# A change to a kernel

A Trainium2 kernel in raw Bass. Each change is traced through the code before it is run; then its result is given, and at the end why.

## The inputs

The reference program's inputs, by name, type and shape:

~~~text
x: float32 [32, 100, 256]
ctx_1024: float32 [32, 361, 256]
L0_attn_Wq_down: float32 [256, 1024]
L0_attn_Wk_down: float32 [256, 1024]
L0_attn_Wv_down: float32 [256, 1024]
L0_attn_Wq_up_c: float32 [64, 8]
L0_attn_Wq_up_e: float32 [64, 8]
L0_attn_Wk_up_c: float32 [64, 8]
L0_attn_Wk_up_e: float32 [64, 8]
L0_attn_Wv_up: float32 [64, 16]
L0_attn_Wc: float32 [256, 256]
L0_xattn_Wq: float32 [256, 256]
L0_xattn_bq: float32 [256]
L0_xattn_Wk: float32 [256, 256]
L0_xattn_bk: float32 [256]
L0_xattn_Wv: float32 [256, 256]
L0_xattn_bv: float32 [256]
L0_xattn_Wo: float32 [256, 256]
L0_xattn_bo: float32 [256]
L0_ffn_gate_w: float32 [64, 256]
L0_ffn_gate_b: float32 [64]
L0_ffn_w1: float32 [64, 176, 256]
L0_ffn_w2: float32 [64, 256, 176]
L0_ffn_w3: float32 [64, 176, 256]
L0_ffn_ws1: float32 [352, 256]
L0_ffn_ws2: float32 [256, 352]
L0_ffn_ws3: float32 [352, 256]
L1_attn_Wq: float32 [256, 256]
L1_attn_bq: float32 [256]
L1_attn_Wk: float32 [256, 256]
L1_attn_bk: float32 [256]
L1_attn_Wv: float32 [256, 256]
L1_attn_bv: float32 [256]
L1_attn_Wo: float32 [256, 256]
L1_attn_bo: float32 [256]
L1_xattn_Wqkv: float32 [768, 256]
L1_xattn_Wout: float32 [256, 256]
L1_xattn_b_out: float32 [256]
L1_xattn_Wgate: float32 [256, 256]
L1_xattn_b_gate: float32 [256]
L1_xattn_gamma: float32 [256]
L1_xattn_beta: float32 [256]
L1_ffn_norm1_w: float32 [256]
L1_ffn_w1: float32 [1024, 256]
L1_ffn_act_scale: float32 [1]
L1_ffn_act_bias: float32 [1]
L1_ffn_norm2_w: float32 [1024]
L1_ffn_w2: float32 [256, 1024]
~~~

## The kernel

This version passes the check below. Parts that the changes do not touch are left out, as marked.

~~~python
from contextlib import ExitStack
import numpy as np
import concourse.bass as bass
from concourse import mybir
F32 = mybir.dt.float32
F32R = mybir.dt.float32r
BF16 = mybir.dt.bfloat16
U32 = mybir.dt.uint32
ALU = mybir.AluOpType
ACT = mybir.ActivationFunctionType
AXIS_X = mybir.AxisListType.X
T = 100
D = 256
P = 128
KC = D // P
# ... lines 16 to 20 left out
LN_EPS = 1e-5
# ... lines 22 to 26 left out
    def before(i, u, j=0, steps=1):
# ... lines 28 to 37 left out
        self.eng, self.sem, self.i, self.per_iter, self.k = eng, sem, i, per_iter, 0
# ... lines 39 to 41 left out
    def wait(self, back=0):
# ... lines 43 to 51 left out
    def sb(self, name, shape, dt=F32):
        return self.ctx.enter_context(self.nc.sbuf_tensor(f"{self.stage}_{name}", shape, dt))
    def ps(self, name, shape, dt=F32):
        return self.ctx.enter_context(self.nc.psum_tensor(f"{self.stage}_{name}", shape, dt))
    def sem(self, name):
        self.semaphores.append(self.nc.alloc_semaphore(f"{self.stage}_{name}"))
        return self.semaphores[-1]
# ... lines 59 to 156 left out
class Norm:
# ... lines 158 to 163 left out
        self.mv = s.sb(tag + "mv", [rows, lots, 2])
        self.spare = s.sb(tag + "spare", [rows, 1])
        self.var = s.sb(tag + "var", [rows, lots])
        self.rstd = s.sb(tag + "rstd", [rows, lots])
        self.power = s.sb(tag + "power", [rows, lots])
        self.var_ready = s.sem(tag + "var_ready")
        self.rstd_ready = s.sem(tag + "rstd_ready")
        self.power_set = s.sem(tag + "power_set")
# ... lines 172 to 177 left out
    def steps_of(self, dve, links, i, sources, outs, out_ready):
        nc, mv = self.nc, self.mv
# ... lines 180 to 193 left out
def self_attention(nc, NB, x_in, x_out, w, later_weights):
    G = GROUPS
    E2 = DH // 2
    EXP_SCALE = float(DH) ** -0.5
    with ExitStack() as ctx:
# ... lines 199 to 237 left out
        const_ready, power_set = s.sem("const_ready"), s.sem("power_set")
# ... lines 239 to 242 left out
        qk_done, roped, copied, summed = (s.sem(n) for n in ("qk_done", "roped", "copied", "summed"))
        kq_turned, kqT_ready = s.sem("kq_turned"), s.sem("kqT_ready")
        scored, max_ready = s.sem("scored"), s.sem("max_ready")
# ... lines 246 to 255 left out
        with nc.Block() as block:
# ... lines 257 to 445 left out
            def _(act):
# ... lines 447 to 476 left out
                def exponential(b):
                    act.wait_ge(shifted, at(b, 1, 1))
                    act.wait_ge(av_done, at(later(b, -1), 1, 1))
                    nc.scalar.activation(prob[:].rearrange("p (h a) -> p h a", h=HPG), A[:T, :, 0:G * T], ACT.Exp,
                                         scale=EXP_SCALE).then_inc(exp_ready, 1)
# ... lines 482 to 547 left out
            def _(dve):
# ... lines 549 to 581 left out
                def add_residual(b):
# ... lines 583 to 594 left out
                    nc.vector.tensor_scalar(o_var[:], o_mv[:, 1:2], LN_EPS, None, ALU.add).then_inc(o_var_ready, 1)
                def finish(b):
# ... lines 597 to 599 left out
                    nc.vector.tensor_scalar(x_o[:, k, :], r[:], o_mv[:, 0:1], o_rstd[:], ALU.subtract, ALU.mult).then_inc(out_ready, 1)
# ... lines 601 to 612 left out
def cross_attention_strided(nc, NB, x_in, x_out, w, src_len, slot_rows, contrib, held):
# ... lines 614 to 623 left out
    with held.ctx:
# ... lines 625 to 651 left out
        mv = s.sb("mv", [T, 2, 2])
        var = s.sb("var", [T, 1])
        rstd = s.sb("rstd", [T, 2, 1])
        power = s.sb("power", [T, 1])
        ln_eps = s.sb("ln_eps", [T, 1])
# ... lines 657 to 659 left out
        S = s.ps("S", [P, LANES, 512])
# ... lines 661 to 663 left out
        zero_set, const_ready, power_set = (s.sem(n) for n in ("zero_set", "const_ready", "power_set"))
# ... lines 665 to 669 left out
        scored, first_max, max_ready, less_ready, prob_ready = (s.sem(n) for n in ("scored", "first_max", "max_ready", "less_ready", "prob_ready"))
        p_turned, pT_ready, av_done, rec_ready, y_ready = (s.sem(n) for n in ("p_turned", "pT_ready", "av_done", "rec_ready", "y_ready"))
        y_turned, yT_ready, o_done, xbo_ready, r_ready = (s.sem(n) for n in ("y_turned", "yT_ready", "o_done", "xbo_ready", "r_ready"))
        stats_ready, mv_ready, var_ready, rstd_ready, out_ready = (s.sem(n) for n in ("stats_ready", "mv_ready", "var_ready", "rstd_ready", "out_ready"))
# ... lines 674 to 684 left out
        with nc.Block() as block:
# ... lines 686 to 731 left out
            def _(pe):
# ... lines 733 to 737 left out
                def turn_rows(b):
                    k = b[1] % 2
                    pe.wait_ge(x_loaded[k], loads_of(b, 1))
# ... lines 741 to 746 left out
                def keys(b, g):
                    k = b[1] % 2
                    if g == 0:
                        pe.wait_ge(ctx_loaded[k], loads_of(b, 1))
# ... lines 751 to 842 left out
            def _(act):
# ... lines 844 to 847 left out
                def exponentials(b):
                    k = b[1] % 2
                    act.wait_ge(less_ready, at(b, 1, 1))
                    nc.scalar.activation(prob[:, k, :, 0:KPH - 1], prob[:, k, :, 0:KPH - 1], ACT.Exp, scale=SC)
                    nc.scalar.activation(prob[:, k, 0, KPH - 1:KPH], prob[:, k, 0, KPH - 1:KPH], ACT.Exp, scale=SC).then_inc(prob_ready, 1)
                def keys_out(b):
                    act.wait_ge(k_done, at(b, KC, 1))
                    act.wait_ge(scored, at(later(b, -1), 1, 1))
                    nc.scalar.activation(kT[:, 0].rearrange("p h s -> p (h s)"), K0[:, 0:NH * KPH], ACT.Identity, bias=bk[:, 0:1]).then_inc(k0_ready, 1)
                def y_out(b):
                    act.wait_ge(y_turned, at(b, 1, 1))
                    act.wait_ge(o_done, at(later(b, -1), 1, 1))
                    for g in range(KC):
                        last = nc.scalar.activation(yT[:, g, :], S[:, 2, g * T:(g + 1) * T], ACT.Identity, bias=bv[:, g:g + 1])
# ... lines 862 to 867 left out
                def queries_out(b):
                    act.wait_ge(q_done, at(b, 1, 1))
                    act.wait_ge(scored, at(later(b, -1), 1, 1))
                    for g in range(KC):
                        last = nc.scalar.activation(qT[:, g, :], QV[:, g * T:(g + 1) * T], ACT.Identity, bias=bq[:, g:g + 1])
# ... lines 873 to 895 left out
            def _(pool):
                for sem in (xbo_ready, rstd_ready):
                    pool.sem_inc(sem, LEAD)
                nc.gpsimd.memset(zero[:], 0.0).then_inc(zero_set, 1)
                nc.gpsimd.memset(ln_eps[:], LN_EPS)
                nc.gpsimd.memset(power[:], -0.5).then_inc(power_set, 1)
                nc.gpsimd.memset(prob[:], 0.0).then_inc(const_ready, 1)
                pool.wait_ge(power_set, 1)
                pool.wait_ge(w_in, W_ALL)
                def add_bias(b):
                    k = b[1] % 2
                    pool.wait_ge(res_loaded[k], loads_of(b, 1))
                    pool.wait_ge(r_ready, at(later(b, -2), 1, 1))
                    nc.gpsimd.tensor_tensor(x_bo[:, k, :], x_res[:, k, :], bo[:], ALU.add).then_inc(xbo_ready, 1)
                def root(b):
                    k = b[1] % 2
                    pool.wait_ge(var_ready, at(b, 1, 1))
                    pool.wait_ge(out_ready, at(later(b, -2), 1, 1))
                    nc.gpsimd.tensor_tensor(rstd[:, k, :], var[:], power[:], ALU.pow).then_inc(rstd_ready, 1)
# ... lines 915 to 921 left out
            def _(dve):
                for sem in (k1_ready, first_max, max_ready, less_ready, pT_ready, rec_ready, y_ready, r_ready, stats_ready, mv_ready, var_ready,
# ... lines 924 to 926 left out
                dve.wait_ge(power_set, 1)
                dve.wait_ge(w_in, W_ALL)
                def maxima(b):
# ... lines 930 to 933 left out
                    nc.vector.tensor_tensor(smax[:, 0, 0:1], smax[:, 0, 0:1], S[:T, 0, KPH - 1:KPH], ALU.max).then_inc(max_ready, 1)
                def less(b):
                    k = b[1] % 2
                    dve.wait_ge(max_ready, at(b, 1, 1))
                    dve.wait_ge(p_turned, at(later(b, -2), 1, 1))
                    nc.vector.tensor_tensor(of_lanes(k, 0, KPH - 1), scores(0, KPH - 1),
                                            smax[:].unsqueeze(3).to_broadcast([T, LANES, KC, KPH - 1]), ALU.subtract)
                    nc.vector.tensor_tensor(prob[:, k, 0, KPH - 1:KPH], S[:T, 0, KPH - 1:KPH], smax[:, 0, 0:1], ALU.subtract).then_inc(less_ready, 1)
# ... lines 942 to 949 left out
                def finish(b):
                    k = b[1] % 2
                    dve.wait_ge(rstd_ready, at(b, 1, 1))
                    dve.wait_ge(stored[k], 16 * (b[1] // 2) + 16 + b[0] * 16)
                    nc.vector.tensor_scalar(x_o[:, k, :], r[:, k, :], mv[:, k, 0:1], rstd[:, k, :], ALU.subtract, ALU.mult).then_inc(out_ready, 1)
# ... lines 955 to 960 left out
                def moments(b):
                    k = b[1] % 2
                    dve.wait_ge(r_ready, at(b, 1, 1))
                    dve.wait_ge(mv_ready, at(b, 1, 0))
                    nc.vector.bn_stats(stats[:], r[:, k, :]).then_inc(stats_ready, 1)
                    dve.wait_ge(stats_ready, at(b, 1, 1))
                    dve.wait_ge(out_ready, at(later(b, -2), 1, 1))
                    nc.vector.memset(spare[:], 0.0)
                    nc.vector.bn_aggr(mv[:, k, :], stats[:]).then_inc(mv_ready, 1)
                    dve.wait_ge(mv_ready, at(b, 1, 1))
                    dve.wait_ge(rstd_ready, at(b, 1, 0))
                    nc.vector.tensor_tensor(var[:], mv[:, k, 1:2], ln_eps[:], ALU.add).then_inc(var_ready, 1)
# ... lines 973 to 1007 left out
def route(nc, NB, x_in, w, slot_rows, xz, held, ffn):
    NT = NB * T // P
    M = FS // HC
    with held.ctx:
# ... lines 1012 to 1057 left out
        hot_ready, chosen_ready, counted, th_ready, h1_ready, hT_ready = (s.sem(n) for n in (
            "hot_ready", "chosen_ready", "counted", "th_ready", "h1_ready", "hT_ready"))
# ... lines 1060 to 1072 left out
        with nc.Block() as block:
            @block.sync
            def _(sp):
# ... lines 1076 to 1079 left out
                def again(b):
                    k = b[1] % 2
                    sp.wait_ge(scattered[k], loads_of(later(b, -2), TOPK))
# ... lines 1083 to 1102 left out
            def _(pe):
# ... lines 1104 to 1108 left out
                def turn_rows(b):
                    k = b[1] % 2
                    pe.wait_ge(x_loaded[k], loads_of(b, 1))
# ... lines 1112 to 1159 left out
            def _(act):
                for sem in (xT_ready, e_ready, th_ready):
# ... lines 1162 to 1167 left out
                def exponentials(b):
# ... lines 1169 to 1172 left out
                    nc.scalar.activation(e[:, k, :], GL[:, 0:EXPERTS], ACT.Exp, bias=nmax[:], accum_out=esum[:]).then_inc(e_ready, 1)
                def gates(b):
# ... lines 1175 to 1177 left out
                    nc.scalar.activation(th[:], H1[k][:HC, :], ACT.Tanh, scale=0.5).then_inc(th_ready, 1)
# ... lines 1179 to 1186 left out
            def _(pool):
                nc.gpsimd.memset(ones[:], 1.0).then_inc(ones_set, 1)
                pool.wait_ge(pad_set, 1)
                def scatter(b):
                    k = b[1] % 2
                    pool.wait_ge(routes_ready, at(b, 1, 1))
                    pool.wait_ge(again_loaded[k], loads_of(b, 2))
# ... lines 1194 to 1204 left out
            def _(dve):
# ... lines 1206 to 1253 left out
                def gate_hidden(b):
                    k = b[1] % 2
                    dve.wait_ge(th_ready, at(b, 1, 1))
# ... lines 1257 to 1289 left out
                def routes(b):
                    k = b[1] % 2
                    dve.wait_ge(slot_w_ready, at(b, 1, 1))
                    dve.wait_ge(scattered[k], loads_of(later(b, -2), TOPK))
# ... lines 1294 to 1296 left out
                def add_rows(b):
                    k = b[1] % 2
                    dve.wait_ge(z_done, at(b, 1, 1))
                    dve.wait_ge(again_loaded[k], loads_of(b, 2))
                    dve.wait_ge(z_stored[k], loads_of(later(b, -2), 1))
# ... lines 1302 to 1337 left out
                def ternary_weights():
# ... lines 1339 to 1352 left out
                    nc.vector.tensor_scalar(w1[:], w1[:], ROUND, 1.0, ALU.subtract, ALU.min).then_inc(ternary, 1)
                    nc.vector.tensor_scalar(w2[:], w2[:], ROUND, 1.0, ALU.subtract, ALU.min).then_inc(ternary, 1)
# ... lines 1355 to 1359 left out
def experts(nc, NB, w, slot_rows, contrib, held):
    with held.ctx:
        s, U = held.s, held.s.U
        done, before = counts(U)
# ... lines 1364 to 1383 left out
        xT_ready, th_ready, y_ready = s.sem("xT_ready"), s.sem("th_ready"), s.sem("y_ready")
# ... lines 1385 to 1387 left out
        with nc.Block() as block:
# ... lines 1389 to 1447 left out
            def _(act):
                for sem in (xT_ready, th_ready, y_ready):
                    act.sem_inc(sem, U)
                def body(i, first):
# ... lines 1452 to 1454 left out
                    for u in range(U):
                        act.wait_ge(up_done, done(i, u))
                        nc.scalar.activation(th[:, u, :], B[u][:, 0:FE], ACT.Tanh, scale=0.5).then_inc(th_ready, 1)
                    for u in range(U):
# ... lines 1459 to 1462 left out
                        nc.scalar.activation(y[:, u, :], B[u][:, 0:D], ACT.Copy, scale=sums[:, u, 0:1]).then_inc(y_ready, 1)
# ... lines 1464 to 1467 left out
            def _(dve):
# ... lines 1469 to 1496 left out
                def body(i, first):
                    read_records(i)
                    for u in range(U):
                        dve.wait_ge(th_ready, done(i, u))
# ... lines 1501 to 1512 left out
def linear_attention(nc, NB, xz, contrib, x_out, held):
    EPS = 1e-6
# ... lines 1515 to 1517 left out
    with held.ctx:
# ... lines 1519 to 1558 left out
        ln_eps = s.sb("ln_eps", [T, 4])
        flow_eps = s.sb("flow_eps", [P, 2 * KC * 2])
        minus = s.sb("minus", [T, 4])
        nmean = s.sb("nmean", [T, 4])
        shift = s.sb("shift", [T, 4])
        stats = s.sb("stats", [T, 4, 6])
        mv = s.sb("mv", [T, 4, 2])
        var = s.sb("var", [T, 4])
        rstd = s.sb("rstd", [T, 4])
# ... lines 1568 to 1570 left out
        ones_set, power_set, half_set = (s.sem(n) for n in ("ones_set", "power_set", "half_set"))
        xz_loaded, rows_loaded, stored = ([s.sem(f"{n}{k}") for k in range(2)] for n in ("xz_loaded", "rows_loaded", "stored"))
        halved, sixth_ready, third_ready, added = (s.sem(n) for n in ("halved", "sixth_ready", "third_ready", "added"))
        stats_ready, mv_ready, var_ready, rstd_ready = (s.sem(n) for n in ("stats_ready", "mv_ready", "var_ready", "rstd_ready"))
        x3_ready, kept, nmean_ready, shift_ready, x_turned, xT_ready = (s.sem(n) for n in ("x3_ready", "kept", "nmean_ready", "shift_ready", "x_turned", "xT_ready"))
        qk_done, th_ready, qk_ready, qke_ready = (s.sem(n) for n in ("qk_done", "th_ready", "qk_ready", "qke_ready"))
# ... lines 1577 to 1593 left out
        with nc.Block() as block:
# ... lines 1595 to 1622 left out
            def _(pool):
                for sem in (nmean_ready, rstd_ready, shift_ready):
# ... lines 1625 to 1629 left out
                nc.gpsimd.memset(ln_eps[:], LN_EPS)
                nc.gpsimd.memset(flow_eps[:], EPS)
                nc.gpsimd.memset(power[:], -0.5).then_inc(power_set, 1)
                pool.wait_ge(power_set, 1)
                def add_halves(b):
                    k = b[1] % 2
                    pool.wait_ge(rows_loaded[k], loads_of(b, 1))
                    nc.gpsimd.tensor_tensor(rows[:, k, :, 0:3, :], rows[:, k, :, 0:3, :], rows[:, k, :, 3:6, :], ALU.add).then_inc(halved, 1)
                def add_rows(b):
                    k = b[1] % 2
                    pool.wait_ge(halved, at(b, 1, 1))
                    pool.wait_ge(xz_loaded[k], loads_of(b, 1))
# ... lines 1642 to 1646 left out
                def roots(b, has):
                    four = slice(0 if has(2) else 2, 4 if has(-3) else 2)
                    pool.wait_ge(var_ready, at(b, 1, 1))
                    pool.wait_ge(shift_ready, at(later(b, -1), 1, 1))
                    nc.gpsimd.tensor_tensor(nmean[:, four], mv[:, four, 0], minus[:, four], ALU.mult).then_inc(nmean_ready, 1)
# ... lines 1652 to 1655 left out
                    nc.gpsimd.tensor_tensor(rstd[:, four], var[:, four], power[:, four], ALU.pow).then_inc(rstd_ready, 1)
                    pool.wait_ge(nmean_ready, at(b, 1, 1))
                    pool.wait_ge(rstd_ready, at(b, 1, 1))
                    nc.gpsimd.tensor_tensor(shift[:, four], nmean[:, four], rstd[:, four], ALU.mult).then_inc(shift_ready, 1)
# ... lines 1660 to 1667 left out
            def _(pe):
                for sem, per in ((x_turned, 1), (qk_done, KC), (v_done, 1), (qk_turned, 2), (den_done, 1), (ab_done, 1), (cons_done, 1),
                                 (esummed, 1), (kv_done, 1), (attended, 1), (y_turned, 1), (o_done, 1)):
                    pe.sem_inc(sem, per * LEAD)
# ... lines 1672 to 1682 left out
                def project(b, j):
                    half = j // 2
                    if j == 0:
                        pe.wait_ge(xT_ready, at(b, 1, 1))
                        pe.wait_ge(th_ready, at(later(b, -1), 2 * KC, 2 * KC))
# ... lines 1688 to 1772 left out
                def project_out(b):
                    pe.wait_ge(yT_ready, at(b, 1, 1))
                    pe.wait_ge(r_ready, at(later(b, -1), 1, 1))
                    if b[1] + 2 < NU:
                        pe.wait_ge(th_ready, at(later(b, 2), 2 * KC, 2 * KC))
# ... lines 1778 to 1815 left out
            def _(act):
                for sem, per in ((x3_ready, 1), (xT_ready, 1), (th_ready, 2 * KC), (qk_ready, 1), (qke_ready, 1), (tok_ready, 2), (ecs_ready, 1),
                                 (yT_ready, 1), (out_ready, 1), (alloc_ready, 1), (raised, 1)):
                    act.sem_inc(sem, per * LEAD)
                act.wait_ge(half_set, 1)
                def normalise(b):
                    k = b[1] % 2
                    act.wait_ge(shift_ready, at(later(b, -2), 1, 1))
                    act.wait_ge(x_turned, at(later(b, -2), 1, 1))
                    act.wait_ge(kept, at(later(b, -2), 1, 1))
                    for two in range(2):
                        last = nc.scalar.activation(x_3[:, k, two, :], acc[:, k, two, :], ACT.Identity, scale=rstd[:, two:two + 1],
                                                    bias=shift[:, two:two + 1])
                    last.then_inc(x3_ready, 1)
                def finish(b):
                    k = b[1] % 2
                    act.wait_ge(shift_ready, at(later(b, 3), 1, 1))
                    act.wait_ge(stored[k], 16 * (b[1] // 2) + 16 + b[0] * 16)
                    for two in range(2):
                        last = nc.scalar.activation(x_o[:, k, two, :], r[:, k, two, :], ACT.Identity, scale=rstd[:, 2 + two:3 + two],
                                                    bias=shift[:, 2 + two:3 + two])
# ... lines 1837 to 1841 left out
                def gates(b):
                    act.wait_ge(qk_ready, at(later(b, -1), 1, 1))
                    act.wait_ge(qke_ready, at(later(b, -1), 1, 1))
                    for j in range(2 * KC):
                        if j % 2 == 0:
                            act.wait_ge(qk_done, at(b, KC, j // 2 + 1))
                        nc.scalar.activation(th[:, j, :], X[1 + j // 2][:, (j % 2) * W2T:(j % 2 + 1) * W2T], ACT.Tanh,
                                             scale=0.5, bias=b_half[:, j:j + 1]).then_inc(th_ready, 1)
                def gates_e(b):
                    k = b[1] % 2
                    act.wait_ge(th_ready, at(b, 2 * KC, 2 * KC))
                    act.wait_ge(cons_done, at(later(b, -2), 1, 1))
                    act.wait_ge(attended, at(later(b, -2), 1, 1))
                    nc.scalar.activation(qk[:, k].rearrange("p j t -> p (j t)"), th[:].rearrange("p j t -> p (j t)"), ACT.Copy,
                                         scale=0.5, bias=0.5).then_inc(qk_ready, 1)
                    nc.scalar.activation(qke[:, k].rearrange("p j t -> p (j t)"), th[:].rearrange("p j t -> p (j t)"), ACT.Copy,
                                         scale=0.5, bias=0.5 + EPS).then_inc(qke_ready, 1)
# ... lines 1859 to 1865 left out
                def allocate(b):
# ... lines 1867 to 1869 left out
                    nc.scalar.activation(alloc[:], sink, ACT.Tanh, scale=0.5).then_inc(alloc_ready, 1)
                    act.wait_ge(comp_ready, at(later(b, -1), 1, 1))
                    nc.scalar.activation(wide(ecs[:]), wide(clipped[:]), ACT.Exp).then_inc(ecs_ready, 1)
                def raise_allocation(b):
                    act.wait_ge(alloc_ready, at(b, 1, 1))
                    nc.scalar.activation(wide(alloc[:]), wide(alloc[:]), ACT.Copy, bias=1.0).then_inc(raised, 1)
# ... lines 1876 to 1879 left out
                def body(b, has):
# ... lines 1881 to 1894 left out
                    if has(2):
                        normalise(later(b, 2))
# ... lines 1897 to 1900 left out
            def _(dve):
                for sem, per in ((kept, 1), (v_ready, 1), (summed, 1), (sums_ready, 1), (wt1_ready, 1),
                                 (inv_ready, 1), (wt2_ready, 1), (clip_ready, 1), (rec_ready, 1), (comp_ready, 1), (vc_ready, 1),
                                 (kv_ready, 1), (g_ready, 1), (y_ready, 1), (r_ready, 1)):
                    dve.sem_inc(sem, per * LEAD)
                for sem, per in ((stats_ready, 1), (mv_ready, 1), (var_ready, 1)):
                    dve.sem_inc(sem, per * (LEAD - 2))
                def moments(b, has):
# ... lines 1909 to 1916 left out
                    dve.wait_ge(shift_ready, at(later(b, -1), 1, 1))
                    for n, src in lots:
                        last = nc.vector.bn_stats(stats[:, n, :], src)
                    last.then_inc(stats_ready, 1)
                    dve.wait_ge(stats_ready, at(b, 1, 1))
                    nc.vector.memset(spare[:], 0.0)
                    for n, src in lots:
                        last = nc.vector.bn_aggr(mv[:, n, :], stats[:, n, :])
                    last.then_inc(mv_ready, 1)
                    dve.wait_ge(mv_ready, at(b, 1, 1))
                    four = slice(lots[0][0], lots[-1][0] + 1)
                    nc.vector.tensor_tensor(var[:, four], mv[:, four, 1], ln_eps[:, four], ALU.add).then_inc(var_ready, 1)
# ... lines 1929 to 2031 left out
                def begin(b, has):
                    if b[1] == FIRST:
                        dve.wait_ge(power_set, 1)
# ... lines 2035 to 2041 left out
def cross_attention(nc, NB, x_in, x_out, w, src_len, held):
    NCH = 3
    STEP = (src_len - 1) // NCH
    ROWS = STEP + 1
    assert STEP * NCH + 1 == src_len and ROWS <= P
    G = GROUPS
    LOTS = NCH + 1
    WIDE = src_len + ROWS
    H2 = DH // 2
    EXP_SCALE = float(DH) ** -0.5
    with held.ctx:
# ... lines 2053 to 2069 left out
        rows_t = s.sb("rows_t", [ROWS, 2, LOTS, D])
        rows_n = s.sb("rows_n", [ROWS, 2, LOTS, D])
        rows_T = s.sb("rows_T", [P, 2, KC, WIDE])
        k_c = s.sb("k_c", [ROWS, LOTS, D])
        k_s = s.sb("k_s", [ROWS, LOTS, D])
        kq = s.sb("kq", [ROWS, 2, LOTS, HEADS, 32])
        kqT = s.sb("kqT", [P, 2, G, WIDE])
        q2T = s.sb("q2T", [P, G, T])
        v1 = s.sb("v1", [ROWS, 2, NCH, HEADS, 32])
        prob = s.sb("prob", [ROWS, NCH, HEADS * T])
# ... lines 2080 to 2086 left out
        dg = s.sb("dg", [T, 2 * D])
        th = s.sb("th", [T, D])
        dif = s.sb("dif", [T, D])
        r = s.sb("r", [T, D])
        x_o = s.sb("x_o", [T, 2, D])
        stats = s.sb("stats", [ROWS, LOTS, 6])
# ... lines 2093 to 2098 stand in the diff
        o_var = s.sb("o_var", [T, 1])
        o_rstd = s.sb("o_rstd", [T, 1])
        spare = s.sb("spare", [T, 1])
        A = s.ps("A", [P, 4, 512])
        C = [s.ps(f"C{k}", [P, 512]) for k in range(3)]
        CA = s.ps("CA", [P, 512])
        w_in = held.w_in
        padded, v_set, cleared, power_set = (s.sem(n) for n in ("padded", "v_set", "cleared", "power_set"))
        fused, fused_sb, wide_ready = s.sem("fused_in_psum"), s.sem("fused_in_sbuf"), s.sem("wide_ready")
# ... lines 2108 to 2114 stand in the diff
        scored, max_ready = s.sem("scored"), s.sem("max_ready")
        q2_turned, q2_ready = s.sem("q2_turned"), s.sem("q2_ready")
        shifted, exp_ready = s.sem("shifted"), s.sem("exp_ready")
        biased, last_biased = s.sem("biased"), s.sem("last_biased")
        v_done, v_ready = s.sem("v_done"), s.sem("v_ready")
        av_done, oT_ready = s.sem("av_done"), s.sem("oT_ready")
        y_turned, rec_ready, y_ready = s.sem("y_turned"), s.sem("rec_ready"), s.sem("y_ready")
        yT_turned, yT_ready, o_done = s.sem("yT_turned"), s.sem("yT_ready"), s.sem("o_done")
        less_ready, dg_ready, th_ready, dif_ready, r_ready = (s.sem(n) for n in ("less_ready", "dg_ready", "th_ready", "dif_ready", "r_ready"))
# ... lines 2124 to 2129 left out
        with nc.Block() as block:
            @block.sync
            def _(sp):
# ... lines 2133 to 2135 left out
                def rows(b):
                    k = b[1] % 2
                    sp.wait_ge(normed, at(b, 1, -1))
                    n_ = b[0] * 2 + b[1]
                    sp.dma_start(rows_t[0:T, k, NCH, :], x_in[n_]).then_inc(loaded[k], 16)
                    for c in range(NCH):
                        sp.dma_start(rows_t[:, k, c, :], w["ctx"][n_, c * STEP:c * STEP + ROWS, :]).then_inc(loaded[k], 16)
# ... lines 2143 to 2163 left out
            def _(pe):
                for sem, per in ((turned, KC), (projected, 2), (kq_turned, G), (scored, G), (q2_turned, 1), (shifted, NCH), (v_done, 2),
                                 (av_done, NCH), (y_turned, 1), (yT_turned, 1), (o_done, 1)):
                    pe.sem_inc(sem, per * LEAD)
# ... lines 2168 to 2176 left out
                def turn_rows(b):
                    k = b[1] % 2
                    pe.wait_ge(normed, at(b, 1, 1))
                    for c in range(KC):
# ... lines 2181 to 2184 left out
                        for n in range(LOTS):
                            o = n * STEP if n < NCH else src_len
                            last = nc.tensor.transpose(C[1 + c][:, o:o + ROWS], rows_n[:, k, n, c * P:(c + 1) * P], ident[:ROWS, :ROWS])
                        last.then_inc(turned, 1)
                def project(bank, o, b, n, wm):
                    k = b[1] % 2
                    a = n * STEP if n < NCH else src_len
                    for c in range(KC):
                        last = nc.tensor.matmul(bank[:ROWS, o:o + D], rows_T[:, k, c, a:a + ROWS], wm[:, c, :], start=(c == 0), stop=(c == KC - 1))
# ... lines 2194 to 2204 left out
                def values_first(b, keys_between):
                    if keys_between:
                        pe.wait_ge(roped, at(later(b, 1), 2, 1))
# ... lines 2208 to 2211 left out
                def values_last(b, keys_between):
                    if keys_between:
                        pe.wait_ge(roped, at(later(b, 1), 2, 2))
# ... lines 2215 to 2217 left out
                def turn_kq(b, j):
# ... lines 2219 to 2226 left out
                    for n in range(LOTS):
                        o = n * STEP if n < NCH else src_len
                        last = nc.tensor.transpose(C[j % 2][:, o:o + ROWS], kq[:, k, n, 4 * j:4 * j + 4, :].rearrange("p h d -> p (h d)"),
                                                   ident[:ROWS, :ROWS])
                    last.then_inc(kq_turned, 1)
                def score(b, j, turned_between):
                    k = b[1] % 2
                    pe.wait_ge(kqT_ready, at(b, G, j + 1))
                    if j == 0:
                        pe.wait_ge(max_ready, at(later(b, -1), G, G))
                    elif turned_between:
                        pe.wait_ge(exp_ready, at(later(b, -1), NCH, j))
                    else:
                        pe.wait_ge(max_ready, at(b, G, j))
# ... lines 2241 to 2245 left out
                def turn_queries(b, keys_between):
                    k = b[1] % 2
                    pe.wait_ge(max_ready, at(b, G, G))
# ... lines 2249 to 2256 left out
                def score_turned(b, n, scores_between):
# ... lines 2258 to 2260 left out
                    if scores_between:
                        pe.wait_ge(max_ready, at(later(b, 1), G, n + 1))
                    else:
                        pe.wait_ge(exp_ready, at(b, NCH, n))
                    for j in range(G):
                        for h in range(HPG):
                            rows = slice(32 * h, 32 * h + DH + 1)
                            last = nc.tensor.matmul(A[:ROWS, h, j * T:(j + 1) * T], kqT[rows, k, j, n * STEP:n * STEP + ROWS], q2T[rows, j, :],
                                                    start=True, stop=True)
                    last.then_inc(shifted, 1)
                def attend(b, n):
# ... lines 2272 to 2274 left out
                    else:
                        pe.wait_ge(last_biased, at(b, 1, 1))
# ... lines 2277 to 2279 left out
                    rows = ROWS if n == NCH - 1 else STEP
# ... lines 2281 to 2345 left out
                    if has(0):
                        attend(b, 1)
                    if has(2):
                        for j in range(1, G):
                            turn_kq(later(b, 2), j)
                periods(pe, NB, FIRST, LAST, REACH, body)
# ... lines 2352 to 2358 stand in the diff
                act.wait_ge(v_set, 1)
                def queries_out(b):
                    act.wait_ge(q2_turned, at(b, 1, 1))
                    act.wait_ge(shifted, at(later(b, -1), NCH, NCH))
                    nc.scalar.activation(q2T[:].rearrange("p g t -> p (g t)"), C[0][:, 0:G * T], ACT.Copy).then_inc(q2_ready, 1)
                def rows_out(b):
                    k = b[1] % 2
                    act.wait_ge(v_done, at(later(b, -2), 2, 2))
                    for c in range(KC):
                        act.wait_ge(turned, at(b, KC, c + 1))
                        nc.scalar.activation(rows_T[:, k, c, :], C[1 + c][:, 0:WIDE], ACT.Identity,
                                             scale=gamma[:, c:c + 1], bias=beta[:, c:c + 1]).then_inc(rowsT_ready, 1)
                def attended_out(b):
# ... lines 2372 to 2377 stand in the diff
                    nc.scalar.activation(prob[:, n, :].rearrange("p (h a) -> p h a", h=HPG), A[:ROWS, :, 0:G * T], ACT.Exp,
                                         scale=EXP_SCALE).then_inc(exp_ready, 1)
                def values_first(b):
                    k = b[1] % 2
                    act.wait_ge(v_done, at(b, 2, 1))
                    act.wait_ge(av_done, at(later(b, -2), NCH, NCH))
                    nc.scalar.activation(v1[:, k, 0:2, :, 0:DH].rearrange("p n h d -> p (n h) d"),
                                         C[0][:ROWS, :].rearrange("p (a d) -> p a d", d=DH), ACT.Copy).then_inc(v_ready, 1)
                def values_last(b):
                    k = b[1] % 2
                    act.wait_ge(v_done, at(b, 2, 2))
                    nc.scalar.activation(v1[:, k, 2, :, 0:DH], C[1][:ROWS, 0:D].rearrange("p (a d) -> p a d", d=DH), ACT.Copy).then_inc(v_ready, 1)
# ... lines 2390 to 2393 left out
                def gate(b):
                    act.wait_ge(dg_ready, at(b, 1, 1))
                    act.wait_ge(dif_ready, at(later(b, -1), 1, 1))
                    nc.scalar.activation(th[:], dg[:, D:2 * D], ACT.Tanh, scale=0.5).then_inc(th_ready, 1)
# ... lines 2398 to 2402 left out
                def body(b, has):
# ... lines 2404 to 2408 left out
                        attended_out(later(b, -1))
                    if has(0):
                        exponential(b, 0)
                        exponential(b, 1)
                    if has(1):
# ... lines 2414 to 2419 stand in the diff
                        values_last(later(b, 1))
                    if has(2):
                        kq_out(later(b, 2), 0)
                    if has(-1):
                        gate(later(b, -1))
# ... lines 2425 to 2435 stand in the diff
                pool.wait_ge(cleared, 2)
                def apply_bias(b, n):
                    pool.wait_ge(exp_ready, at(b, NCH, n + 1))
                    chunk = prob[:, n, :].rearrange("p (h t) -> p h t", t=T)
                    nc.gpsimd.tensor_tensor(chunk, chunk, exp_bias[:, n, :].unsqueeze(1).to_broadcast([ROWS, HEADS, T]),
                                            ALU.mult).then_inc(biased, 1)
                def finish_rope(b):
                    k = b[1] % 2
                    pool.wait_ge(roped, at(b, 2, 2))
# ... lines 2445 to 2449 left out
                    nc.gpsimd.tensor_tensor(out[:, :, 0:H2], plain[:, :, 0, :], cross[:, :, 1, :], ALU.subtract)
                    nc.gpsimd.tensor_tensor(out[:, :, H2:DH], plain[:, :, 1, :], cross[:, :, 0, :], ALU.add).then_inc(summed, 1)
                def raise_power(b):
                    pool.wait_ge(var_ready, at(b, 1, 1))
                    pool.wait_ge(normed, at(later(b, -1), 1, 1))
                    nc.gpsimd.tensor_tensor(rstd[:], var[:], power[:], ALU.pow).then_inc(rstd_ready, 1)
# ... lines 2456 to 2459 left out
                def residual(b):
                    k = b[1] % 2
                    pool.wait_ge(res_loaded[k], loads_of(b, 1))
                    pool.wait_ge(r_ready, at(later(b, -2), 1, 1))
                    nc.gpsimd.tensor_tensor(less[:, k, 0:D], bo[:], x_res[:, k, :], ALU.subtract)
# ... lines 2465 to 2474 left out
                    if has(0):
                        apply_bias(b, 1)
                        residual(b)
                raise_power((0, 0))
                pool.wait_ge(w_in, W_ALL)
# ... lines 2480 to 2486 stand in the diff
                nc.vector.memset(rows_t[:, :, NCH, :], 0.0).then_inc(padded, 1)
                dve.wait_ge(w_in, W_ALL)
                nc.vector.tensor_copy(bo_wide[:], bo_col[:].unsqueeze(2).to_broadcast([P, KC, T])).then_inc(wide_ready, 1)
                nc.vector.memset(kq[:], 0.0).then_inc(cleared, 1)
                dve.wait_ge(cleared, 1)
# ... lines 2492 to 2498 left out
                def moments(b):
                    k = b[1] % 2
                    dve.wait_ge(loaded[k], loads_of(b, LOTS))
                    for n in range(LOTS):
                        last = nc.vector.bn_stats(stats[:, n, :], rows_t[:, k, n, :])
                    last.then_inc(stats_ready, 1)
                    dve.wait_ge(stats_ready, at(b, 1, 1))
                    nc.vector.memset(spare[:], 0.0)
                    for n in range(LOTS):
                        last = nc.vector.bn_aggr(mv[:, n, :], stats[:, n, :])
# ... lines 2509 to 2523 stand in the diff
                        dve.wait_ge(summed, at(later(b, -1), 1, 1))
                    two = slice(2 * half, 2 * half + 2)
                    src = C[half][:ROWS, :].rearrange("p (n a d) -> p n a d", n=2, d=H2)
                    for dst, table in ((k_c, cos), (k_s, sin)):
                        last = nc.vector.tensor_tensor(dst[:, two, :].rearrange("p n (a d) -> p n a d", d=H2), src,
                                                       table[:, two, :].unsqueeze(2).to_broadcast([ROWS, 2, 2 * HEADS, H2]), ALU.mult)
                    last.then_inc(roped, 1)
                def maxima(b, j):
# ... lines 2532 to 2535 left out
                    nc.vector.tensor_reduce(kq[:T, k, NCH, 4 * j:4 * j + 4, DH:DH + 1].rearrange("p h o -> p (h o)"), A[:T, :, 0:src_len],
                                            axis=AXIS_X, op=ALU.max).then_inc(max_ready, 1)
                def apply_bias(b):
# ... lines 2539 to 2541 left out
                    nc.vector.tensor_tensor(chunk, chunk, exp_bias[:, n, :].unsqueeze(1).to_broadcast([ROWS, HEADS, T]),
                                            ALU.mult).then_inc(last_biased, 1)
# ... lines 2544 to 2551 left out
                def differ(b):
# ... lines 2553 to 2555 left out
                    dve.wait_ge(th_ready, at(later(b, -1), 1, 1))
                    dve.wait_ge(dif_ready, at(later(b, -1), 1, 1))
                    nc.vector.tensor_tensor(dg[:], C[2][:T, :], less[:, k, :], ALU.add).then_inc(dg_ready, 1)
                def mix(b):
                    k = b[1] % 2
                    dve.wait_ge(th_ready, at(b, 1, 1))
# ... lines 2562 to 2571 left out
                    nc.vector.tensor_scalar(o_var[:], o_mv[:, 1:2], LN_EPS, None, ALU.add).then_inc(o_var_ready, 1)
                def finish(b):
# ... lines 2574 to 2576 left out
                    nc.vector.tensor_scalar(x_o[:, k, :], r[:], o_mv[:, 0:1], o_rstd[:], ALU.subtract, ALU.mult).then_inc(out_ready, 1)
                def body(b, has):
# ... lines 2579 to 2588 left out
                    if has(2):
                        rope(later(b, 2), 1)
                    if has(3):
                        moments(later(b, 3))
                    if has(-2):
                        finish(later(b, -2))
# ... lines 2595 to 2609 stand in the diff
    F = 1024
    FC = F // P
    EPS_N, EPS_Q = 1e-8, 1e-5
    NT = NB * T // P
    assert NT * P == NB * T
    with held.ctx:
# ... lines 2616 to 2656 left out
        power_set, const_ready = s.sem("power_set"), s.sem("const_ready")
# ... lines 2658 to 2673 left out
        with nc.Block() as block:
# ... lines 2675 to 2702 left out
            def _(pool):
# ... lines 2704 to 2708 left out
                nc.gpsimd.memset(eps[:, 2:3], LN_EPS).then_inc(power_set, 1)
                pool.wait_ge(power_set, 1)
# ... lines 2711 to 2794 left out
            def _(act):
                for sem in (x_squared, relu_done, h_squared, h_summed, h_ready, xiT_ready, hiT_ready):
                    act.sem_inc(sem, LEAD)
                def square_x(b, slot):
                    k = b[1] % 2
                    act.wait_ge(x_loaded[k], loads_of(b, 1))
                    act.wait_ge(x_squared, at(b, 1, 0))
                    nc.scalar.activation(sq_x[:], x_t[:, k, :], ACT.Square, scale=1.0 / D ** 0.5,
# ... lines 2803 to 2807 left out
                def relu(b, slot):
# ... lines 2809 to 2812 left out
                    nc.scalar.activation(h[:, k, :], H[k][:], ACT.Relu, scale=backw[:, slot, 1:2]).then_inc(relu_done, 1)
# ... lines 2814 to 2817 left out
                def sum_h(b, slot):
# ... lines 2819 to 2821 left out
                    nc.scalar.activation(sq_h[:], h[:, k, :], ACT.Square, scale=a_root[:, 0:1], bias=a_root[:, 1:2],
                                         accum_out=ss[:, slot, 0:1]).then_inc(h_summed, 1)
                def scale_h(b):
                    k = b[1] % 2
                    act.wait_ge(h_summed, at(b, 1, 1))
                    nc.scalar.activation(h[:, k, :], h[:, k, :], ACT.Identity, scale=a_s[:, 0:1], bias=a_s[:, 1:2]).then_inc(h_ready, 1)
# ... lines 2828 to 2850 left out
            def _(dve):
# ... lines 2852 to 2863 left out
                def norm_x(b, slot):
                    k = b[1] % 2
                    dve.wait_ge(x_loaded[k], loads_of(b, 1))
# ... lines 2867 to 2885 left out
                def finish(b):
# ... lines 2887 to 2889 left out
                    nc.vector.tensor_scalar(x_o[:, k, :], r[:], o_mv[:, 0:1], o_rstd[:], ALU.subtract, ALU.mult).then_inc(out_ready, 1)
# ... lines 2891 to 2896 left out
                def whole_h(b):
                    dve.wait_ge(h_scaled, at(b, 1, 1))
                    dve.wait_ge(h_turned, at(b, 1, 0))
                    nc.vector.tensor_scalar(hi[:], hn[:], ROUND, 127.0, ALU.subtract, ALU.min).then_inc(hi_ready, 1)
                def whole_x(b):
                    dve.wait_ge(x_scaled, at(b, 1, 1))
                    dve.wait_ge(x_turned, at(b, 1, 0))
                    nc.vector.tensor_scalar(xi[:], xn[:], ROUND, 127.0, ALU.subtract, ALU.min).then_inc(xi_ready, 1)
                def residual(b, slot):
                    k = b[1] % 2
                    dve.wait_ge(y_done, at(b, 1, 1))
                    dve.wait_ge(res_loaded[k], loads_of(b, 1))
# ... lines 2909 to 2946 left out
def at(b, per, nth):
    i, off = b
    return i * (2 * per) + ((off + LEAD) * per + nth)
def later(b, d):
    return (b[0], b[1] + d)
def loads_of(b, dmas):
    i, off = b
    return i * (16 * dmas) + 16 * dmas * (off // 2 + 1)
def periods(eng, NB, first, last, reach, body, lo=2):
# ... lines 2956 to 3000 left out
def position_bias(lq, lkv, length=128):
    pos = np.arange(length, dtype=np.float32)
    dist = np.abs(pos[None, :] - pos[:, None])
    bias = (np.exp(-dist * np.float32(0.1)) - dist * np.float32(0.05)).astype(np.float64)
    return (resize_matrix(length, lq).T.astype(np.float64) @ bias @ resize_matrix(length, lkv).astype(np.float64)).astype(np.float32)
def shape_constants(src_len, batch):
# ... lines 3007 to 3017 left out
    bias = position_bias(T, src_len)
    c["exp_bias_xa"] = np.exp(np.stack([bias[:, a:a + step + 1].T for a in first[:3]], 1).astype(np.float64)).astype(np.float32)
# ... lines 3020 to 3085 left out
~~~

## The check

Each version is built for the chip and then run in the instruction-level simulator with its race detector on. The run must end, and the outputs must be finite and agree with the reference within bounds. A version can fail by a data race, a semaphore race, a deadlock, NaN or inf, wrong values, a read of memory that it has not written, or a refusal by the build. The simulator fills memory that was never written with NaN and refuses most reads of bytes that still belong to an earlier tile.

## Change 1, to the kernel above

~~~diff
--- before.py
+++ after.py
@@ -2093,6 +2093,10 @@
         mv = s.sb("mv", [ROWS, LOTS, 2])
         var = s.sb("var", [ROWS, LOTS])
         rstd = s.sb("rstd", [ROWS, LOTS])
+        nmean = s.sb("nmean", [ROWS, LOTS])
+        shift = s.sb("shift", [ROWS, LOTS])
+        nothing = s.sb("nothing", [ROWS, LOTS])
+        ln_eps = s.sb("ln_eps", [ROWS, LOTS])
         power = s.sb("power", [ROWS, LOTS])
         o_stats = s.sb("o_stats", [T, 6])
         o_mv = s.sb("o_mv", [T, 2])
@@ -2108,7 +2112,8 @@
         loaded = [s.sem(f"loaded{k}") for k in range(2)]
         res_loaded = [s.sem(f"res_loaded{k}") for k in range(2)]
         stored = [s.sem(f"stored{k}") for k in range(2)]
-        stats_ready, mv_ready, var_ready, rstd_ready, normed = (s.sem(n) for n in ("stats_ready", "mv_ready", "var_ready", "rstd_ready", "normed"))
+        stats_ready, mv_ready, var_ready, rstd_ready, shift_ready, normed = (s.sem(n) for n in (
+            "stats_ready", "mv_ready", "var_ready", "rstd_ready", "shift_ready", "normed"))
         turned, rowsT_ready = s.sem("turned"), s.sem("rowsT_ready")
         projected, roped, summed = s.sem("projected"), s.sem("roped"), s.sem("summed")
         kq_turned, kqT_ready = s.sem("kq_turned"), s.sem("kqT_ready")
@@ -2352,7 +2357,7 @@
             @block.scalar
             def _(act):
                 for sem, per in ((rowsT_ready, KC), (kqT_ready, G), (q2_ready, 1), (exp_ready, NCH), (v_ready, 2), (oT_ready, 1), (yT_ready, 1),
-                                 (th_ready, 1)):
+                                 (th_ready, 1), (normed, 1)):
                     act.sem_inc(sem, per * LEAD)
                 act.wait_ge(w_in, W_ALL)
                 act.wait_ge(cleared, 2)
@@ -2372,6 +2377,15 @@
                     act.wait_ge(av_done, at(b, NCH, NCH))
                     act.wait_ge(y_turned, at(later(b, -1), 1, 1))
                     nc.scalar.activation(oT[:].rearrange("p g t -> p (g t)"), CA[:, 0:G * T], ACT.Copy).then_inc(oT_ready, 1)
+                def normalise(b):
+                    k = b[1] % 2
+                    act.wait_ge(loaded[k], loads_of(b, LOTS))
+                    act.wait_ge(shift_ready, at(b, 1, 1))
+                    act.wait_ge(turned, at(later(b, -2), KC, KC))
+                    for n in range(LOTS):
+                        last = nc.scalar.activation(rows_n[:, k, n, :], rows_t[:, k, n, :], ACT.Identity, scale=rstd[:, n:n + 1],
+                                                    bias=shift[:, n:n + 1])
+                    last.then_inc(normed, 1)
                 def exponential(b, n):
                     act.wait_ge(shifted, at(b, NCH, n + 1))
                     act.wait_ge(av_done, at(later(b, -1), NCH, n + 1))
@@ -2414,6 +2428,8 @@
                         values_first(later(b, 1))
                     if has(-1):
                         y_out(later(b, -1))
+                    if has(3):
+                        normalise(later(b, 3))
                     if has(0):
                         exponential(b, 2)
                     if has(1):
@@ -2425,11 +2441,14 @@
                     if has(2):
                         for j in range(1, G):
                             kq_out(later(b, 2), j)
+                normalise((0, 0))
                 periods(act, NB, FIRST, LAST, REACH, body)
             @block.gpsimd
             def _(pool):
                 for sem, per in ((rstd_ready, 1), (summed, 1), (biased, NCH - 1), (less_ready, 1), (o_rstd_ready, 1)):
                     pool.sem_inc(sem, per * LEAD)
+                nc.gpsimd.memset(nothing[:], 0.0)
+                nc.gpsimd.memset(ln_eps[:], LN_EPS)
                 nc.gpsimd.memset(power[:], -0.5).then_inc(power_set, 1)
                 nc.gpsimd.memset(v1[:], 1.0).then_inc(v_set, 1)
                 pool.wait_ge(power_set, 1)
@@ -2480,7 +2499,7 @@
                 periods(pool, NB, FIRST, LAST, REACH, body)
             @block.vector
             def _(dve):
-                for sem, per in ((stats_ready, 1), (mv_ready, 1), (var_ready, 1), (normed, 1), (roped, 2), (max_ready, G), (last_biased, 1),
+                for sem, per in ((stats_ready, 1), (mv_ready, 1), (var_ready, 1), (shift_ready, 1), (roped, 2), (max_ready, G), (last_biased, 1),
                                  (rec_ready, 1), (y_ready, 1), (dg_ready, 1), (dif_ready, 1), (r_ready, 1), (o_stats_ready, 1),
                                  (o_mv_ready, 1), (o_var_ready, 1), (out_ready, 1)):
                     dve.sem_inc(sem, per * LEAD)
@@ -2509,15 +2528,13 @@
                     last.then_inc(mv_ready, 1)
                     dve.wait_ge(mv_ready, at(b, 1, 1))
                     dve.wait_ge(rstd_ready, at(later(b, -1), 1, 1))
-                    nc.vector.tensor_scalar(var[:], mv[:, :, 1], LN_EPS, None, ALU.add).then_inc(var_ready, 1)
-                def normalise(b):
-                    k = b[1] % 2
+                    dve.wait_ge(shift_ready, at(later(b, -1), 1, 1))
+                    nc.vector.tensor_tensor(var[:], mv[:, :, 1], ln_eps[:], ALU.add)
+                    nc.vector.tensor_tensor(nmean[:], nothing[:], mv[:, :, 0], ALU.subtract).then_inc(var_ready, 1)
+                def centre(b):
                     dve.wait_ge(rstd_ready, at(b, 1, 1))
-                    dve.wait_ge(turned, at(later(b, -2), KC, KC))
-                    for n in range(LOTS):
-                        last = nc.vector.tensor_scalar(rows_n[:, k, n, :], rows_t[:, k, n, :], mv[:, n, 0:1], rstd[:, n:n + 1],
-                                                       ALU.subtract, ALU.mult)
-                    last.then_inc(normed, 1)
+                    dve.wait_ge(normed, at(later(b, -1), 1, 1))
+                    nc.vector.tensor_tensor(shift[:], nmean[:], rstd[:], ALU.mult).then_inc(shift_ready, 1)
                 def rope(b, half):
                     dve.wait_ge(projected, at(b, 2, half + 1))
                     if half == 0:
@@ -2595,15 +2612,16 @@
                     if has(1):
                         maxima(later(b, 1), 2)
                     if has(3):
-                        normalise(later(b, 3))
+                        centre(later(b, 3))
                     if has(-1):
                         differ(later(b, -1))
                     if has(1):
                         maxima(later(b, 1), 3)
                     if has(0):
                         apply_bias(b)
+                dve.wait_ge(power_set, 1)
                 moments((0, 0))
-                normalise((0, 0))
+                centre((0, 0))
                 periods(dve, NB, FIRST, LAST, REACH, body)
 ROUND = 12582912.0
 def bit_ffn(nc, NB, x_in, x_out, held):
~~~

### Trace

1. Hunks in order.
- 2093: adds `nmean`, `shift`, `nothing`, `ln_eps`, each `[ROWS, LOTS]` F32.
- 2108: adds semaphore `shift_ready`.
- 2352: the LEAD credit for `normed` moves to ACT.
- 2372: `normalise` on ACT, one ACTIVATE per lot from `rows_t` into `rows_n`.
- 2414 and 2425: called as `later(b, 3)` and `(0, 0)`.
- Pool: memsets of `nothing` and `ln_eps` before `power`.
- 2480: DVE's `normed` credit becomes `shift_ready`.
- 2509: `var` by tensor_tensor, new `nmean`; `normalise` becomes `centre`, writing `shift`.
- 2595: DVE calls `centre`, and waits on `power_set` before `moments((0, 0))`.

2. New tiles and space. LOTS = NCH + 1 = 4, so each row is 16 bytes per partition, 64 in all before padding. Growth is small and the total cannot be formed. One semaphore is added; the count in use is left out.

3. Are `nothing` and `ln_eps` written before the first read? Pool issues `memset(nothing)`, `memset(ln_eps)`, then `memset(power[:], -0.5).then_inc(power_set, 1)`. The Trainium skill's GPSIMD page warns that consecutive Pool instructions are no barrier between cores. Each core still finishes its own share of one before starting the next, and the increment needs all eight cores done. So `power_set` = 1 covers both earlier memsets. `dve.wait_ge(power_set, 1)` stands before `moments((0, 0))`, the first reader. Pool waits for nothing before these memsets, so that wait is met.

4. Operands. `mv[:, :, 1]` is [ROWS, 4] with step 2, matching `ln_eps` and `var`. All operands are F32 in SBUF starting at partition 0, so the hazard of inputs in different quadrants does not arise. The ACTIVATE takes `rstd[:, n:n + 1]` and `shift[:, n:n + 1]` as per-partition scale and bias, which the ScalarE page allows. Value: `nmean` = 0 − mean, `shift` = −mean·rstd, and x·rstd + shift = (x − mean)·rstd. The formula agrees up to rounding. Rows T and up of lot NCH hold the zeros of `memset(rows_t[:, :, NCH, :], 0.0)`; with variance 0, eps keeps rstd finite.

5. `var` has no increment of its own. Can Pool read it early? `nmean` follows on DVE and carries `var_ready`. VectorE is a strict FIFO, and a held or overlapped successor completes behind its predecessor in the same pipe, so `var_ready` at `nmean`'s completion covers `var`.

6. Does `centre` read `nmean` on its own engine too early? The skill's VectorE page says queue order alone does not make a same-engine read-after-write safe. Here `centre` waits `rstd_ready, at(b, 1, 1)`. Pool's `raise_power` increments that only after `var_ready, at(b, 1, 1)`, which `nmean` completed. The chain also makes `rstd` visible.

7. Overwrites, for blocks 0 and 1.
- `var`(1) waits `rstd_ready` of 0, so Pool has read `var`(0).
- `nmean`(1) waits `shift_ready` of 0, so `centre`(0) has read it.
- `rstd`(1): `raise_power` waits `normed` of 0, after ACT read `rstd`; `centre`(0) read it still earlier, since ACT waited for `shift_ready`(0).
- `shift`(1): `centre` waits `normed` of 0.
- `mv`(1): its readers are now only the two DVE ops of `moments`(0), ahead on the same queue and complete before `shift_ready`(0). `bn_aggr`(1) stands behind DVE's wait on `stats_ready` of 1, whose increment is on the last `bn_stats`(1), issued after those two ops, so that wait covers them.

No overwrite is left open.

8. `rows_t` and `rows_n`. `sp.wait_ge(normed, at(b, 1, -1))` equals LEAD + off − 1, the value after `normalise` of b − 2 in the same slot. ACT's last lot carries that increment, and `moments` of b − 2 precedes it through `shift_ready`. A new load therefore clears both readers. ACT itself waits `loaded[k]` for 4 DMAs; the next load of that slot cannot start until `normed`, so no stray increment meets the wait. `rows_n[k]` is rewritten after `turned` of b − 2. PE reads after `pe.wait_ge(normed, at(b, 1, 1))`.

9. Counts. For (0,0), `shift_ready` at later −1 is LEAD, met by DVE's credit. `normed` at later −1 is LEAD, met by ACT's credit. `turned` at later −2 is (LEAD − 1)·KC, met by PE's LEAD·KC. After block 0, `normed` is LEAD + 1, which Pool's `raise_power`(1) asks for. A middle block off adds one each. Every increment of `normed` is now ACT's and every one of `shift_ready` is DVE's, so the waits keep a single source.

10. Can ACT waiting for DVE close a cycle? Period b on ACT, from the exponentials on: exponentials 0 and 1, `values_first`(b+1), `y_out`(b−1), `normalise`(b+3), exponential 2, `values_last`, `kq_out` 0, `gate`, `kq_out` 1 to 3. On DVE `centre`(b+3) follows `maxima`(b+1, 2).
- That maximum needs score j = 2, which waits `exp_ready` of b at 2: exponentials 0 and 1, ahead of `normalise`.
- Score j = 3 needs exponential 2, but `maxima`(b+1, 3) stands after `centre`.
- `score_turned`(b, 2) waits `max_ready` 3 of b+1, which precedes `centre`.
- Pool's `apply_bias`(b, 1) needs exponential 1 only.
- `differ`(b−1), which `gate` needs, stands after `centre`, and `gate` after `normalise`: the same direction.

No cycle appears among the printed lines; part of PE's, Pool's and SP's order is left out.

11. First and last trips. The prologue runs `normalise((0, 0))` after `w_in`, `cleared` and `v_set`. The printed part of DVE's setup depends on no later ACT work. `rows_out` of block b+2 is absent from the printed ACT body after `attended_out`, so its place must be in the few earlier hidden lines; its input `normed`(b+2) came from the preceding period or the prologue. On the last trips `has(3)` gates `moments`, `centre` and `normalise` alike, so none waits without its partner.

12. Weighing: no fault is found. The riskiest new access is ACT's read of single-buffered `shift` and `rstd` while DVE and Pool run ahead. `dve.wait_ge(normed, at(later(b, -1), 1, 1))` and Pool's equal wait close it. What remains is the hidden queue order for a deadlock. The forecast is that the version passes.

Verdict before the run: it passes the check (chance of passing: 88 in 100).

### Result

The version passed the check. It also gave the right result on a Trainium2 chip.

## Why change 1 passed

A near version failed with a data race:

~~~text
RaceCondition: Single-core race (core 0)
READ(xa_ln_eps) without proper synchronization with prior op WRITE(xa_ln_eps) which is Pool instruction #519, but this READ is only synchronized with Pool instructions through #517.
Prior Instruction I-10422 :  PL Memset out=[dt.float32@xa_ln_eps_set:[[4, 121], [1, 4]]] mode=Const constant=925353388 
Current Instruction I-10674 : DVE TensorTensor wait:S[xa_shift_ready]>=4 out=[dt.float32@xa_var_set:[[4, 121], [1, 4]]] in=[dt.float32@xa_mv_set+1:[[8, 121], [2, 4]], dt.float32@xa_ln_eps_set:[[4, 121], [1, 4]]] op=AluOpType.add 
~~~

From that version to this one:

~~~diff
--- before.py
+++ after.py
@@ -2620,4 +2620,5 @@
                     if has(0):
                         apply_bias(b)
+                dve.wait_ge(power_set, 1)
                 moments((0, 0))
                 centre((0, 0))
~~~

The easiest break was the first read of the new constants. The old `tensor_scalar(var[:], mv[:, :, 1], LN_EPS, None, ALU.add)` carried its epsilon as an immediate. The new add reads `ln_eps[:]`, and the `nmean` subtract reads `nothing[:]`, both written by Pool on another queue.

For block (0, 0) the waits around that add order nothing of Pool's memsets. `rstd_ready` at `later(b, -1)` is met by Pool's opening credit, issued before them. `shift_ready` is met by DVE's own credit, the `>=4` in the message.

The near version lacked `dve.wait_ge(power_set, 1)` ahead of `moments((0, 0))`. Its message names that pair: Pool #519, the memset of `xa_ln_eps`, against the DVE add, which was synchronized only through #517. `nothing` likely stood open in the same way; the run stopped before showing it.

In the passing version `power_set` rises on the `power` memset, issued after both constants. By the GPSIMD page, each core finishes its share before its next instruction, and the semaphore needs all eight, so the wait covers all three. That DVE must wait at all is a rule from the skill: engines run in parallel and synchronize only through semaphores.

The single-buffered `shift`, `rstd` and `nmean` are held by the `normed` and `shift_ready` waits.

The trace in hindsight. Step 3 decided it: it asked who writes `ln_eps` and `nothing`, and closed that with `power_set`. The near run confirms that line is needed. Recounted: `turned` needs (LEAD − 1)·KC; Pool's second block needs `normed` at LEAD + 1; `at(b, 1, -1)` is LEAD + off − 1.

Step 12 ranked `shift` and `rstd` as the riskiest access, while the near version broke at `ln_eps`; the access was closed all the same.

Step 10 left part of the queue order open, and step 11 guessed that `rows_out` stands in hidden lines. The pass settles for the simulator that no deadlock arises, and the chip gave the right result in its own run.

To carry over. When an immediate becomes a tile that another engine fills, check that the reader is ordered after that fill before its first read, for instance by a wait on an increment carried by that fill or by a later compute instruction of the filling engine. A wait met by an opening credit issued before the fill does not order the fill.
